# A change to a kernel

A Trainium2 kernel in Tile for eight cores. Each change is traced through the code before it is run; then its result is given, and at the end why.

## The inputs

From the reference program:

~~~python
kernel_name = 'mk_adaln_d1_jaxref_r4_f95c16'
~~~

The reference program's inputs, by name, type and shape, before any split over the cores:

~~~text
L0_attn_u: bfloat16 [1, 2048, 512]
L0_attn_in_proj_w: bfloat16 [2320, 512]
L0_attn_conv_w: bfloat16 [1280, 4]
L0_attn_conv_b: bfloat16 [1280]
L0_attn_dt_bias: bfloat16 [16]
L0_attn_A_log: bfloat16 [16]
L0_attn_D_skip: bfloat16 [16]
L0_attn_norm_w: bfloat16 [1024]
L0_attn_out_proj_w: bfloat16 [512, 1024]
L0_ffn_w_gate: bfloat16 [512, 2048]
L0_ffn_w_up: bfloat16 [512, 2048]
L0_ffn_w_down: bfloat16 [2048, 512]
L0_c: bfloat16 [1, 512]
L0_wmod: bfloat16 [512, 3072]
~~~

## The kernel

This version passes the check below.

~~~python
import numpy as np
import concourse.bass as bass
import concourse.tile as tile
from concourse import mybir
import ml_dtypes
BF = mybir.dt.bfloat16
F32 = mybir.dt.float32
AF = mybir.ActivationFunctionType
OP = mybir.AluOpType
ALL = [list(range(8))]
def input_shard_spec():
    return {"L0_wmod": (None, ("core_a", "core_b", "hbm"))}
def _consts():
    i = np.arange(128)
    ident = np.eye(128)
    neg = np.where(i[None, :] < i[:, None], -1e30, 0.0)
    q, a = i // 16, i % 16
    mk = ((a[:, None] == a[None, :]) & (q[:, None] < q[None, :])).astype(np.float64)
    id3 = np.zeros((128, 16))
    for h in range(16):
        id3[[h, 64 + h, 96 + h], h] = 1.0
    tri = (i[:, None] <= i[None, :]).astype(np.float64)
    cb = np.concatenate([ident, tri, neg, mk, id3], axis=1).astype(ml_dtypes.bfloat16)
    j8 = np.arange(8)
    aw = np.concatenate([q[None, :] < j8[:, None], j8[:, None] < j8[None, :]], axis=1).astype(np.float32)
    s3 = np.zeros((24, 8), np.float32)
    for r in range(8):
        s3[3 * r:3 * r + 3, r] = 1.0
    return cb, aw, s3
def kernel(tc, ins, outs):
    nc = tc.nc
    V, S, G, T, SP = nc.vector, nc.scalar, nc.gpsimd, nc.tensor, nc.sync
    u = ins["L0_attn_u"]
    w_in = ins["L0_attn_in_proj_w"]
    w_out = ins["L0_attn_out_proj_w"]
    out = outs[0]
    cbn, awn, s3n = _consts()
    cb_d = nc.inline_tensor(cbn, "const_bf")
    aw_d = nc.inline_tensor(awn, "const_aw")
    s3_d = nc.inline_tensor(s3n, "const_s3")
    nz_d = nc.inline_tensor(np.repeat((np.arange(8) != 0).astype(np.float32), 128).reshape(8, 128, 1), "const_nz")
    import contextlib
    es = contextlib.ExitStack()
    with es:
        cp = es.enter_context(tc.tile_pool(name="cp", bufs=1))
        ep_es = contextlib.ExitStack()
        ep = ep_es.enter_context(tc.tile_pool(name="ep", bufs=1, side="right"))
        pp = es.enter_context(tc.tile_pool(name="pp", bufs=6, space=bass.MemoryType.PSUM))
        pa = es.enter_context(tc.tile_pool(name="pa", bufs=2, space=bass.MemoryType.PSUM))
        def ps(dt=F32, n=512):
            return pp.tile([128, n], dt, tag="b", name="psb")
        def pacc():
            return pa.tile([128, 512], F32, tag="a", name="psa")
        es.enter_context(tc.manual_schedule())
        XTa = cp.tile([128, 8, 2, 128], BF, name="XTa")
        XTb = cp.tile([128, 8, 2, 128], BF, name="XTb")
        ZT = cp.tile([128, 8, 4, 128], BF, name="ZT")
        woT = cp.tile([128, 8, 512], BF, name="woT")
        mall = cp.tile([24, 384], F32, name="mall")
        dall = cp.tile([8, 16], F32, name="dall")
        Sx = cp.tile([128, 1024], BF, name="Sx")
        Pin = cp.tile([128, 1024], BF, name="Pin")
        every = cp.tile([128, 2, 8, 512], BF, name="every")
        cc = es.enter_context(tc.collective(
            replica_groups=ALL, sems=12,
            shared_outs=[t[:] for t in (XTa, XTb, ZT, woT, mall, dall, Sx, Pin, every)]))
        sem_i = [0]
        def bcast(dst, src, **pat):
            sem = cc.sems[sem_i[0]]
            sem_i[0] += 1
            inc = cc.remote_dma_broadcast_einops(dst, src, remote_sem=sem, **pat)
            cc.wait_inc(sem, inc, acquire=[dst])
        ccol = cp.tile([128, 4], BF, name="ccol")
        wm = cp.tile([128, 4, 384], BF, name="wm")
        cb = cp.tile([128, 528], BF, name="cb")
        ident, neg, mk, id3 = cb[:, 0:128], cb[:, 256:384], cb[:, 384:512], cb[:, 512:528]
        cwr = cp.tile([10, 512], BF, name="cwr")
        hv = cp.tile([128, 3, 16], BF, name="hv")
        wn = cp.tile([128, 4, 512], BF, name="wn")
        wnd = cp.tile([16, 512], BF, name="wnd")
        xm = cp.tile([128, 2, 512], BF, name="xm")
        xh = cp.tile([128, 512], BF, name="xh")
        nz = cp.tile([128, 1], F32, name="nz")
        s3 = cp.tile([24, 8], F32, name="s3")
        aw = cp.tile([8, 136], F32, name="aw")
        cbr = cp.tile([1, 1280], BF, name="cbr")
        nw = cp.tile([128, 1], BF, name="nw")
        won = cp.tile([128, 4, 128], BF, name="won")
        wg = cp.tile([128, 4, 2048], BF, name="wg")
        wu = cp.tile([128, 4, 2048], BF, name="wu")
        wd = cp.tile([128, 16, 512], BF, name="wd")
        SP.dma_start(cb[:, 0:128], cb_d[:, 0:128])
        SP.dma_start(cwr[:], ins["L0_attn_conv_w"][:, :].rearrange("(t p) k -> t (p k)", p=128))
        S.dma_start(ccol[:], ins["L0_c"][0, :].rearrange("(k p) -> p k", p=128))
        S.dma_start(wm[:], ins["L0_wmod"][:, :].rearrange("(k p) n -> p k n", p=128))
        S.preload_act_table_set("natural_log_exp_and_others")
        G.dma_start(s3[:], s3_d[:, :])
        G.dma_start(hv[:, 0, :], ins["L0_attn_dt_bias"][:].partition_broadcast(128))
        G.dma_start(hv[:, 1, :], ins["L0_attn_A_log"][:].partition_broadcast(128))
        G.dma_start(cb[:, 128:528], cb_d[:, 128:528])
        G.dma_start(hv[:, 2, :], ins["L0_attn_D_skip"][:].partition_broadcast(128))
        pid = SP.partition_id()
        V.memset(xh[:], 0.0)
        SP.dma_start(wn[:, 0, :], w_in[bass.ds(pid * 128 + 1024, 128), :])
        SP.dma_start(xm[:], u[0, bass.ds(pid * 256, 256), :].rearrange("(t p) d -> p t d", p=128))
        SP.dma_start(xh[0:3, :], u[0, bass.ds((pid * 256 + 2045) % 2048, 3), :])
        SP.dma_start(wn[:, 2:4, :], w_in[2048:2304, :].rearrange("(t p) k -> p t k", p=128))
        SP.dma_start(wnd[:], w_in[2304:2320, :])
        SP.dma_start(nz[:], nz_d[bass.ds(pid, 1), :, :].rearrange("a p o -> (a p) o"))
        SP.dma_start(wn[:, 1, :], w_in[bass.ds(pid * 128, 128), :])
        SP.dma_start(cbr[:], ins["L0_attn_conv_b"][:].unsqueeze(0))
        SP.dma_start(won[:], w_out[:, bass.ds(pid * 128, 128)].rearrange("(t p) k -> p t k", p=128))
        SP.dma_start(nw[:], ins["L0_attn_norm_w"][bass.ds(pid * 128, 128)].unsqueeze(1))
        SP.dma_start(aw[:], aw_d[:, :])
        M0 = ep.tile([128, 16, 256], BF, name="M0")
        wup = M0[:, 0:2, :].rearrange("p h l -> p (h l)")
        V.memset(wup, 0.0)
        epsc = cp.tile([128, 1], F32, name="epsc")
        V.memset(epsc[:], 1e-5)
        ones_bf = cp.tile([128, 128], BF, name="ones_bf")
        V.memset(ones_bf[:], 1.0)
        dA3 = cp.tile([128, 2, 128], F32, name="dA3")
        V.memset(dA3[:], 0.0)
        cf = ep.tile([128, 256], F32, name="cf")
        V.memset(cf[:, 128:256], 1.0)
        TRI, TRI1, ONES = cf[:, 0:256], cf[:, 0:128], cf[:, 128:256]
        pw = pacc()
        def warm(n):
            for _ in range(n):
                T.matmul(pw[:], wup[:, 0:128], wup, start=True, stop=True)
        diag = ep.tile([128, 40, 128], BF, name="diag")
        cwf = cp.tile([128, 10, 4], F32, name="cwf")
        warm(5)
        pcw = ps(BF, 1024)
        for k in range(4):
            T.transpose(pcw[:, k * 10:k * 10 + 10], cwr[:, k:512:4], ident[0:10, 0:10])
        V.tensor_copy(cwf[:].rearrange("p t k -> p k t"), pcw[:, 0:40].rearrange("p (k t) -> p k t", k=4))
        def mk_diag(i0, i1, eng=0):
            for i in range(i0, i1):
                w = cwf[:, i // 4, i % 4:i % 4 + 1]
                if eng == 0:
                    V.tensor_scalar(diag[:, i, :], ident, w, None, OP.mult)
                else:
                    S.activation(diag[:, i, :], ident, AF.Copy, scale=w)
        ce = cp.tile([128, 4], F32, name="ce")
        S.activation(ce[:], ccol[:], AF.Exp, scale=-1.0)
        mk_diag(0, 9, 1)
        V.tensor_scalar(ce[:], ce[:], 1.0, None, OP.add)
        mk_diag(32, 33)
        V.reciprocal(ce[:], ce[:])
        mk_diag(33, 34)
        scf = cp.tile([128, 4], F32, name="scf")
        sc = cp.tile([128, 4, 3], BF, name="sc")
        V.tensor_tensor(scf[:], ccol[:], ce[:], OP.mult)
        mk_diag(34, 35)
        V.tensor_copy(sc[:, :, 0], scf[:])
        mk_diag(35, 36)
        V.tensor_tensor(scf[:], scf[:], sc[:, :, 0], OP.subtract)
        mk_diag(36, 37)
        V.tensor_copy(sc[:, :, 1], scf[:])
        mk_diag(37, 38)
        V.tensor_tensor(scf[:], scf[:], sc[:, :, 1], OP.subtract)
        mk_diag(38, 39)
        V.tensor_copy(sc[:, :, 2], scf[:])
        mk_diag(39, 40)
        warm(3)
        pm_ = ps()
        for k in range(4):
            T.matmul(pm_[0:3, 0:384], sc[:, k, :], wm[:, k, :], start=(k == 0), stop=(k == 3))
        mrow = cp.tile([3, 384], F32, name="mrow")
        def w_transpose(src, m, dst, eng):
            p = ps(BF, 1024)
            for k in range(4):
                T.transpose(p[:, k * 128:k * 128 + m], src[:, k * 128:(k + 1) * 128], ident[0:m, 0:m])
            v = p[:, 0:512].rearrange("p (k m) -> p k m", k=4)[:, :, 0:m]
            if eng == 0:
                V.tensor_copy(dst, v)
            else:
                S.copy(dst, v)
        xTm = cp.tile([128, 4, 128], BF, name="xTm")
        zTm = cp.tile([128, 4, 128], BF, name="zTm")
        wTl = cp.tile([128, 4, 272], BF, name="wTl")
        S.copy(mrow[:], pm_[0:3, 0:384])
        bcast(mall[:], mrow[:], repeat="R p f -> S (R p) f")
        w_transpose(wn[:, 0, :], 128, xTm[:], 1)
        bcast(XTa[:], xTm[:, 0:2, :], repeat="R p k c -> S p R k c")
        bcast(XTb[:], xTm[:, 2:4, :], repeat="R p k c -> S p R k c")
        def rsqrt(dst, src, scale=1.0):
            S.activation(dst, src, AF.Ln, bias=epsc[:, 0:1], scale=scale)
            S.activation(dst, dst, AF.Exp, scale=-0.5)
        xs = [xm[:, 0, :], xm[:, 1, :], xh[:]]
        mv = cp.tile([128, 3, 2], F32, name="l1mv")
        rs1 = cp.tile([128, 3], F32, name="l1rs")
        st = cp.tile([128, 3, 6], F32, name="l1st")
        xns = [cp.tile([128, 512], BF, name="xn%d" % i) for i in range(3)]
        for i in range(2):
            V.bn_stats(st[:, i, :], xs[i])
            V.bn_aggr(mv[:, i, :], st[:, i, :])
        rsqrt(rs1[:, 0:2], mv[:, 0:2, 1])
        V.bn_stats(st[:, 2, :], xs[2])
        V.bn_aggr(mv[:, 2, :], st[:, 2, :])
        rsqrt(rs1[:, 2:3], mv[:, 2:3, 1])
        for i in range(3):
            V.tensor_scalar(xns[i][:], xs[i], mv[:, i, 0:1], rs1[:, i:i + 1], OP.subtract, OP.mult)
        w_transpose(wn[:, 2, :], 128, wTl[:, :, 0:128], 1)
        w_transpose(wn[:, 3, :], 128, wTl[:, :, 128:256], 0)
        w_transpose(wnd[:], 16, wTl[:, :, 256:272], 0)
        w_transpose(wn[:, 1, :], 128, zTm[:], 1)
        bcast(ZT[:], zTm[:], repeat="R p k c -> S p R k c")
        G.memset(wg[0:1, 0, 0:1], 0.0)
        SP.dma_start(wg[:], ins["L0_ffn_w_gate"][:, :].rearrange("(k p) i -> p k i", p=128))
        mk_diag(9, 13, 1)
        mk_diag(13, 16)
        negA = cp.tile([128, 16], F32, name="negA")
        S.activation(negA[:], hv[:, 1, :], AF.Exp)
        hT = ep.tile([128, 4, 260], BF, name="hT")
        mods = cp.tile([128, 24], F32, name="mods")
        modh = cp.tile([128, 8], F32, name="modh")
        ph = []
        for i in range(3):
            p = ps(BF, 1024)
            ph.append(p)
            for k in range(4):
                if i < 2:
                    T.transpose(p[:, k * 128:(k + 1) * 128], xns[i][:, k * 128:(k + 1) * 128], ident)
                else:
                    T.transpose(p[:, k * 4:k * 4 + 4], xns[i][0:4, k * 128:(k + 1) * 128], ident[0:4, 0:4])
        warm(3)
        p = ps()
        p3 = p[:, 0:24].rearrange("p (r i) -> p r i", i=3)
        for i in range(3):
            T.matmul(p3[:, :, i], mall[:, i * 128:(i + 1) * 128], s3[:], start=True, stop=True)
        warm(4)
        V.tensor_copy(mods[:], p[:, 0:24])
        sa, ca, ga = mods[:, 0:4], mods[:, 4:8], mods[:, 8:12]
        sb_, cb_, gb = mods[:, 12:16], mods[:, 16:20], mods[:, 20:24]
        V.tensor_scalar(ca, ca, 1.0, None, OP.add)
        for k in range(4):
            V.tensor_scalar(hT[:, k, 4:132], ph[0][:, k * 128:(k + 1) * 128], ca[:, k:k + 1], sa[:, k:k + 1], OP.mult, OP.add)
            S.activation(hT[:, k, 132:260], ph[1][:, k * 128:(k + 1) * 128], AF.Identity, bias=sa[:, k:k + 1], scale=ca[:, k:k + 1])
        V.tensor_scalar(modh[:], mods[:, 0:8], nz[:, 0:1], None, OP.mult)
        hh_ = hT[:, :, 1:4]
        V.tensor_tensor(hh_, ph[2][:, 0:16].rearrange("p (k c) -> p k c", c=4)[:, :, 0:3],
                        modh[:, 4:8].unsqueeze(2).to_broadcast([128, 4, 3]), OP.mult)
        V.tensor_tensor(hh_, hh_, modh[:, 0:4].unsqueeze(2).to_broadcast([128, 4, 3]), OP.add)
        pd = ps()
        for tt in range(2):
            for k in range(4):
                T.matmul(pd[:, tt * 16:tt * 16 + 16], hT[:, k, 4 + tt * 128:4 + (tt + 1) * 128],
                         wTl[:, k, 256:272], start=(k == 0), stop=(k == 3))
        dtr = cp.tile([128, 2, 16], F32, name="dtr")
        dt = cp.tile([128, 2, 16], F32, name="dt")
        tmp = cp.tile([128, 2, 16], F32, name="tmpdt")
        V.tensor_tensor(dtr[:], pd[:, 0:32].rearrange("p (t h) -> p t h", t=2),
                        hv[:, 0, :].unsqueeze(1).to_broadcast([128, 2, 16]), OP.add)
        V.scalar_tensor_tensor(tmp[:], dtr[:], -1.0, dtr[:], OP.mult, OP.min)
        S.activation(tmp[:], tmp[:], AF.Exp)
        S.activation(tmp[:], tmp[:], AF.Ln, bias=1.0)
        xbc = ep.tile([128, 10, 260], BF, name="xbc")
        def proj_xbc(t, eng):
            p = ps()
            for k in range(4):
                if t >= 8:
                    w = wTl[:, k, (t - 8) * 128:(t - 7) * 128]
                else:
                    w = (XTa, XTb)[k // 2][:, t, k % 2, :]
                T.matmul(p[:, 0:259], w, hT[:, k, 1:260], start=(k == 0), stop=(k == 3))
            if eng == 0:
                V.tensor_copy(xbc[:, t, 1:260], p[:, 0:259])
            else:
                S.copy(xbc[:, t, 1:260], p[:, 0:259])
        proj_xbc(8, 1)
        proj_xbc(9, 1)
        proj_xbc(0, 1)
        V.tensor_copy(TRI1, cb[:, 128:256])
        V.scalar_tensor_tensor(dt[:], dtr[:], 0.0, tmp[:], OP.max, OP.add)
        dA = cp.tile([128, 3, 16], F32, name="dA")
        V.scalar_tensor_tensor(dA[:, 0:2], dt[:], -1.0, negA[:].unsqueeze(1).to_broadcast([128, 2, 16]), OP.mult, OP.mult)
        V.tensor_tensor(dA[:, 2], dA[:, 0], dA[:, 1], OP.add)
        for o in (0, 64, 96):
            V.tensor_copy(dA3[:, :, o:o + 16], dA[:, 0:2])
        proj_xbc(1, 0)
        pde = ps()
        T.matmul(pde[:, 0:32], TRI1, dA[:, 0:2].rearrange("p t h -> p (t h)"), start=True, stop=True)
        T.matmul(pde[:, 16:48].rearrange("p (t h) -> p t h", t=2), ONES, dA[:, 0:3:2], start=False, stop=True, skip_group_check=True)
        pcs = ps()
        T.matmul(pcs[:, 0:256], dA3[:, 0, :], TRI, start=True, stop=True)
        T.matmul(pcs[:, 128:256], dA3[:, 1, :], TRI1, start=False, stop=True, skip_group_check=True)
        dtot = cp.tile([1, 16], F32, name="dtot")
        V.tensor_copy(dtot[:], pde[0:1, 32:48])
        bcast(dall[:], dtot[:], repeat="R p f -> S (R p) f")
        G.memset(wu[0:1, 0, 0:1], 0.0)
        SP.dma_start(wu[:], ins["L0_ffn_w_up"][:, :].rearrange("(k p) i -> p k i", p=128))
        cst = cp.tile([128, 3, 16], F32, name="cst")
        V.tensor_copy(cst[:], pde[:, 0:48].rearrange("p (t h) -> p t h", t=3))
        dec = cp.tile([128, 2, 16], F32, name="dec")
        V.tensor_tensor(dec[:], cst[:, 2:3].to_broadcast([128, 2, 16]), cst[:, 0:2], OP.subtract)
        lnd = cp.tile([128, 2, 16], F32, name="lnd")
        V.tensor_scalar(lnd[:], dt[:], 1e-30, None, OP.max)
        S.activation(dec[:], dec[:], AF.Exp)
        S.activation(lnd[:], lnd[:], AF.Ln)
        wdec = cp.tile([128, 2, 16], BF, name="wdec")
        V.tensor_tensor(wdec[:], dt[:], dec[:], OP.mult)
        V.tensor_tensor(lnd[:], lnd[:], cst[:, 0:2], OP.subtract)
        cs3 = cp.tile([128, 256], BF, name="cs3")
        r1 = cp.tile([128, 256], F32, name="r1")
        ecs = cp.tile([16, 256], BF, name="ecs")
        S.activation(ecs[:], pcs[0:16, 0:256], AF.Exp)
        V.tensor_copy(cs3[:], pcs[:, 0:256])
        V.tensor_tensor(r1[:], pcs[:, 0:256], cs3[:], OP.subtract)
        V.tensor_copy(cs3[64:128, :], r1[64:128, :])
        V.tensor_tensor(cs3[96:128, :], r1[96:128, :], cs3[96:128, :], OP.subtract)
        cbf = cp.tile([128, 2], F32, name="cbf")
        def conv_cm(t, dst):
            p = ps()
            for k in range(4):
                T.matmul(p[:, 0:256], diag[:, t * 4 + k, :], xbc[:, t, 1 + k:257 + k], start=(k == 0), stop=(k == 3))
            S.activation(dst, p[:, 0:256], AF.Silu, bias=cbf[:, t - 8:t - 7])
        def conv_tm(ts, tt, dst):
            n = len(ts) * 128
            p = ps()
            T.matmul(p[:, 0:n], ones_bf[0:1, :], cbr[:, ts[0] * 128:ts[0] * 128 + n], start=True, stop=True)
            for i, t in enumerate(ts):
                for k in range(4):
                    o = 1 + k + tt * 128
                    T.matmul(p[:, i * 128:(i + 1) * 128], xbc[:, t, o:o + 128], diag[:, t * 4 + k, :],
                             start=False, stop=True, skip_group_check=True)
            S.activation(dst, p[:, 0:n], AF.Silu)
        BT = cp.tile([128, 256], BF, name="BT")
        CT = cp.tile([128, 256], BF, name="CT")
        Bt = cp.tile([128, 2, 128], BF, name="Bt")
        X = ep.tile([128, 2, 1024], BF, name="X")
        Xw = ep.tile([128, 2, 1024], BF, name="Xw")
        XD = ep.tile([128, 2, 1024], BF, name="XD")
        def bc(a, n=64, h=16):
            return a.unsqueeze(2).to_broadcast([128, h, n])
        M1 = ep.tile([128, 16, 128], BF, name="M1")
        CBs = cp.tile([128, 384], BF, name="CBs")
        sz = ep.tile([128, 8, 256], BF, name="sz")
        sel2 = cp.tile([16, 8, 128], BF, name="sel2")
        def sel(h):
            return id3[:, h:h + 1].to_broadcast([128, 128])
        def seg0(i):
            p = ps()
            p3 = p[:].rearrange("p (h l) -> p h l", h=2)
            for j in range(2):
                T.matmul(p3[:, j, :], sel(2 * i + j), cs3[:], start=(j == 0), stop=True, skip_group_check=True)
            T.matmul(p3[:, :, 0:128], ident, neg.unsqueeze(1).to_broadcast([128, 2, 128]), start=False, stop=True, skip_group_check=True)
            for j in range(2):
                h = 2 * i + j
                S.activation(M0[:, h, :], p3[:, j, :], AF.Exp, bias=lnd[:, 0, h:h + 1])
        def mcb(b):
            hh = slice(4 * b, 4 * b + 4)
            V.tensor_tensor(M0[:, hh], M0[:, hh], CBs[:, 0:256].unsqueeze(1).to_broadcast([128, 4, 256]), OP.mult)
            V.tensor_tensor(M1[:, hh], M1[:, hh], CBs[:, 256:384].unsqueeze(1).to_broadcast([128, 4, 128]), OP.mult)
        def seg1(i):
            p = ps()
            p3 = p[:].rearrange("p (h l) -> p h l", h=4)
            for j in range(4):
                T.matmul(p3[:, j, :], sel(4 * i + j), cs3[:, 128:256], start=(j == 0), stop=True, skip_group_check=True)
            T.matmul(p3, ident, neg.unsqueeze(1).to_broadcast([128, 4, 128]), start=False, stop=True, skip_group_check=True)
            for j in range(4):
                h = 4 * i + j
                S.activation(M1[:, h, :], p3[:, j, :], AF.Exp, bias=lnd[:, 1, h:h + 1])
        Ay = cp.tile([128, 8, 256], BF, name="Ay")
        Gz = cp.tile([128, 8, 256], BF, name="Gz")
        def ydiag(b):
            p = ps()
            p3 = p[:].rearrange("p (c l) -> p c l", c=2)
            for c in range(2):
                t = 2 * b + c
                for tt in range(2):
                    T.matmul(p3[:, c, tt * 128:(tt + 1) * 128], XD[:, tt, t * 128:(t + 1) * 128], ident,
                             start=(c == 0 and tt == 0), stop=True, skip_group_check=True)
            for c in range(2):
                for e in range(2):
                    h = 4 * b + 2 * c + e
                    T.matmul(p3[e * 64:e * 64 + 64, c, :], X[:, 0, h * 64:h * 64 + 64], M0[:, h, :],
                             start=False, stop=True, skip_group_check=True)
                    T.matmul(p3[e * 64:e * 64 + 64, c, 128:256], X[:, 1, h * 64:h * 64 + 64], M1[:, h, :],
                             start=False, stop=True, skip_group_check=True)
            V.tensor_tensor(Ay[:, 2 * b:2 * b + 2, :], p3, sz[:, 2 * b:2 * b + 2, :], OP.mult)
        def gz(b):
            p = ps()
            p3 = p[:].rearrange("p (c l) -> p c l", c=2)
            for c in range(2):
                t = 2 * b + c
                T.matmul(p3[:, c, :], sel2[:, t, :], ecs[:], start=True, stop=True)
            V.tensor_tensor(Gz[:, 2 * b:2 * b + 2, :], p3, sz[:, 2 * b:2 * b + 2, :], OP.mult)
        def conv_b():
            p = ps()
            for tt in range(2):
                v = p[:, tt * 128:(tt + 1) * 128]
                T.matmul(v, ones_bf[0:1, :], cbr[:, 1024:1152], start=(tt == 0), stop=True, skip_group_check=True)
                for k in range(4):
                    o = 1 + k + tt * 128
                    T.matmul(v, xbc[:, 8, o:o + 128], diag[:, 32 + k, :], start=False, stop=True, skip_group_check=True)
            S.activation(Bt[:].rearrange("p t c -> p (t c)"), p[:, 0:256], AF.Silu)
        def conv_x(half, tt):
            xs_ = X[:, tt, half * 512:(half + 1) * 512]
            conv_tm(list(range(half * 4, half * 4 + 4)), tt, xs_)
            hs_ = slice(half * 8, half * 8 + 8)
            x3 = xs_.rearrange("p (h c) -> p h c", c=64)
            sl = slice(half * 512, (half + 1) * 512)
            V.tensor_tensor(Xw[:, tt, sl].rearrange("p (h c) -> p h c", c=64), x3, bc(wdec[:, tt, hs_], h=8), OP.mult)
            G.tensor_tensor(XD[:, tt, sl].rearrange("p (h c) -> p h c", c=64), x3, bc(hv[:, 2, hs_], h=8), OP.mult)
        def clip_gate(x, shape, nm):
            m = cp.tile(shape, F32, name=nm)
            V.scalar_tensor_tensor(m[:], x, -1.0, x, OP.mult, OP.max)
            V.tensor_scalar(m[:], m[:], 0.25, None, OP.max)
            s = cp.tile(shape, F32, name=nm + "s")
            V.tensor_scalar(s[:], x, 0.0, 2.0, OP.is_ge, OP.mult)
            V.scalar_tensor_tensor(m[:], s[:], -1.0, m[:], OP.add, OP.mult)
            return m
        proj_xbc(2, 0)
        seg1(0)
        proj_xbc(3, 0)
        seg1(1)
        mk_diag(16, 22)
        proj_xbc(4, 0)
        seg1(2)
        mk_diag(22, 27)
        proj_xbc(5, 0)
        seg1(3)
        mk_diag(27, 32)
        proj_xbc(6, 0)
        seg0(0)
        proj_xbc(7, 0)
        seg0(1)
        dm = cp.tile([8, 8, 16], F32, name="dm")
        V.tensor_tensor(dm[:], dall[:].unsqueeze(1).to_broadcast([8, 8, 16]),
                        aw[:, 128:136].unsqueeze(2).to_broadcast([8, 8, 16]), OP.mult)
        pl = ps()
        T.matmul(pl[:, 0:128], aw[:, 0:128], dm[:].rearrange("j r h -> j (r h)"), start=True, stop=True)
        coef = cp.tile([128, 8, 16], BF, name="coef")
        S.activation(coef[:], pl[:, 0:128].rearrange("p (r h) -> p r h", r=8), AF.Exp)
        Wp = ep.tile([128, 16, 8, 16], BF, name="Wp")
        G.tensor_tensor(Wp[:], coef[:].rearrange("p r h -> p h r").unsqueeze(3).to_broadcast([128, 16, 8, 16]),
                        mk.rearrange("p (r a) -> p r a", r=8).unsqueeze(1).to_broadcast([128, 16, 8, 16]), OP.mult)
        gac = clip_gate(ga, [128, 4], "gac")
        for t in range(4):
            V.tensor_scalar(won[:, t, :], won[:, t, :], gac[:, t:t + 1], None, OP.mult)
        nwf = cp.tile([128, 1], F32, name="nwf")
        V.tensor_copy(nwf[:], nw[:])
        seg0(2)
        wom = cp.tile([128, 512], BF, name="wom")
        p = ps(BF, 1024)
        for t in range(4):
            T.transpose(p[:, t * 128:(t + 1) * 128], won[:, t, :], ident)
        V.tensor_scalar(wom[:], p[:, 0:512], nwf[:, 0:1], None, OP.mult)
        bcast(woT[:], wom[:], repeat="R p f -> S p R f")
        p = ps()
        for i in range(2):
            T.matmul(p[:, i:i + 1], cbr[0:1, 1024 + i * 128:1152 + i * 128], ones_bf[0:1, 0:1], start=True, stop=True)
        V.tensor_copy(cbf[:], p[:, 0:2])
        seg0(3)
        V.tensor_scalar(cb_, cb_, 1.0, None, OP.add)
        gbc = clip_gate(gb, [128, 4], "gbc")
        gbB = cp.tile([128, 4, 128], BF, name="gbB")
        V.tensor_copy(gbB[:], gbc[:].unsqueeze(2).to_broadcast([128, 4, 128]))
        V.tensor_copy(sel2[:].rearrange("p t (a b) -> p (t a) b", a=2), ident[0:16, 0:16].unsqueeze(2).to_broadcast([16, 16, 64]))
        p = ps()
        for k in range(4):
            T.matmul(p[:, k * 128:(k + 1) * 128], gbB[:, k, :], ident, start=True, stop=True)
        gbr = cp.tile([128, 512], F32, name="gbr")
        V.tensor_copy(gbr[:], p[:])
        for i in range(4, 8):
            seg0(i)
        S.preload_act_table_set("silu_and_others")
        conv_b()
        conv_x(0, 0)
        conv_x(0, 1)
        conv_x(1, 0)
        conv_x(1, 1)
        Ssb = cp.tile([128, 1024], BF, name="Ssb")
        def zproj(b):
            p = ps()
            for t in (2 * b, 2 * b + 1):
                for k in range(4):
                    T.matmul(p[:, (t % 2) * 256:(t % 2) * 256 + 256], ZT[:, t, k, :], hT[:, k, 4:260], start=(k == 0), stop=(k == 3))
            S.activation(sz[:, 2 * b:2 * b + 2, :], p[:].rearrange("p (c l) -> p c l", c=2), AF.Silu)
        def state(half):
            p = ps()
            for tt in range(2):
                T.matmul(p[:], Bt[:, tt, :], Xw[:, tt, half * 512:(half + 1) * 512], start=(tt == 0), stop=(tt == 1))
            V.tensor_copy(Ssb[:, half * 512:(half + 1) * 512], p[:])
        conv_cm(8, BT[:])
        state(0)
        conv_cm(9, CT[:])
        state(1)
        bcast(Sx[:], Ssb[:], rearrange="R (S a) f -> S (R a) f")
        p = ps()
        T.matmul(p[:, 0:256], BT[:, 0:128], CT[:], start=True, stop=True)
        T.matmul(p[:, 256:384], BT[:, 128:256], CT[:, 128:256], start=True, stop=True)
        V.tensor_copy(CBs[:], p[:, 0:384])
        Pb = Ssb
        def prefix(half, eng):
            p = ps()
            for j in range(8):
                h = half * 8 + j
                T.matmul(p[:, j * 64:(j + 1) * 64], Wp[:, h, :, :].rearrange("p r a -> p (r a)"),
                         Sx[:, h * 64:(h + 1) * 64], start=True, stop=True, skip_group_check=True)
            o = Pb[:, half * 512:(half + 1) * 512]
            if eng == 0:
                V.tensor_copy(o, p[:])
            else:
                S.copy(o, p[:])
        zproj(0)
        mcb(0)
        zproj(1)
        gz(0)
        mcb(1)
        ydiag(0)
        prefix(0, 1)
        prefix(1, 0)
        bcast(Pin[:], Pb[:], rearrange="R (S a) f -> S (R a) f")
        G.memset(wd[0:1, 0, 0:1], 0.0)
        SP.dma_start(wd[:].rearrange("p (g j) d -> p g j d", j=4),
                     ins["L0_ffn_w_down"][:, :].rearrange("(g p j) d -> p g j d", p=128, j=4))
        zproj(2)
        zproj(3)
        S.preload_act_table_set("natural_log_exp_and_others")
        gz(1)
        ydiag(1)
        mcb(2)
        gz(2)
        ydiag(2)
        mcb(3)
        gz(3)
        ydiag(3)
        for i in range(16):
            G.tensor_tensor(wd[:, i, :], wd[:, i, :], gbr[:], OP.mult)
        y = cp.tile([128, 8, 256], BF, name="y")
        y2 = sz
        rms = cp.tile([128, 2], F32, name="rms")
        x2 = cp.tile([128, 2, 512], F32, name="x2")
        hT2 = cp.tile([128, 4, 256], BF, name="hT2")
        mv2 = cp.tile([128, 2, 2], F32, name="l2mv")
        rs2 = cp.tile([128, 2], F32, name="l2rs")
        st2 = cp.tile([128, 2, 6], F32, name="l2st")
        po = [None, None]
        def y_tile(tt):
            tk = slice(tt * 128, (tt + 1) * 128)
            for b in range(2):
                p = ps()
                p3 = p[:].rearrange("p (c l) -> p c l", c=4)
                for c in range(4):
                    t = 4 * b + c
                    T.matmul(p3[:, c, :], Pin[:, t * 128:(t + 1) * 128], CT[:, tk], start=True, stop=True)
                yb = y[:, 4 * b:4 * b + 4, tk]
                V.tensor_tensor(yb, p3, Gz[:, 4 * b:4 * b + 4, tk], OP.mult)
                V.tensor_tensor(yb, yb, Ay[:, 4 * b:4 * b + 4, tk], OP.add)
        pm = [None, None]
        def sq_tile(tt):
            tk = slice(tt * 128, (tt + 1) * 128)
            pm[tt] = ps()
            for b in range(2):
                S.activation(y2[:, 4 * b:4 * b + 4, tk], y[:, 4 * b:4 * b + 4, tk], AF.Square)
        def o_tile(tt):
            tk = slice(tt * 128, (tt + 1) * 128)
            po[tt] = ps()
            for b in range(2):
                for t in range(4 * b, 4 * b + 4):
                    T.matmul(po[tt][:], y[:, t, tk], woT[:, t, :], start=(t == 0), stop=(t == 7))
                for t in range(4 * b, 4 * b + 4):
                    T.matmul(pm[tt][:, 0:1], y2[:, t, tk], ones_bf[:, 0:1], start=(t == 0), stop=(t == 7))
            rsqrt(rms[:, tt:tt + 1], pm[tt][:, 0:1], scale=1.0 / 1024)
        def x2_tile(tt):
            V.scalar_tensor_tensor(x2[:, tt, :], po[tt][:], rms[:, tt:tt + 1], xm[:, tt, :], OP.mult, OP.add)
            V.bn_stats(st2[:, tt, :], x2[:, tt, :])
            V.bn_aggr(mv2[:, tt, :], st2[:, tt, :])
            rsqrt(rs2[:, tt:tt + 1], mv2[:, tt, 1:2])
            V.tensor_scalar(xns[tt][:], x2[:, tt, :], mv2[:, tt, 0:1], rs2[:, tt:tt + 1], OP.subtract, OP.mult)
        def h2_tile(tt):
            p = ps(BF, 1024)
            for k in range(4):
                T.transpose(p[:, k * 128:(k + 1) * 128], xns[tt][:, k * 128:(k + 1) * 128], ident)
            for k in range(4):
                d = hT2[:, k, tt * 128:(tt + 1) * 128]
                if k < 2:
                    V.tensor_scalar(d, p[:, k * 128:(k + 1) * 128], cb_[:, k:k + 1], sb_[:, k:k + 1], OP.mult, OP.add)
                else:
                    S.activation(d, p[:, k * 128:(k + 1) * 128], AF.Identity, bias=sb_[:, k:k + 1], scale=cb_[:, k:k + 1])
        y_tile(0)
        sq_tile(0)
        o_tile(0)
        y_tile(1)
        sq_tile(1)
        x2_tile(0)
        o_tile(1)
        h2_tile(0)
        ep_es.close()
        wk = es.enter_context(tc.tile_pool(name="wk", bufs=2, side="right", reuse_waits="tile"))
        lp = es.enter_context(tc.tile_pool(name="lp", bufs=1, side="right", reuse_waits="tile"))
        hs = lp.tile([128, 2, 16, 128], BF, name="hs")
        fin = lp.tile([128, 2, 512], BF, name="fin")
        fo = lp.tile([128, 2, 512], F32, name="fo")
        def gu_mm(tt, g):
            tk = slice(tt * 128, (tt + 1) * 128)
            r = []
            for w in (wg, wu):
                p = ps()
                for j in range(4):
                    c0 = g * 512 + j
                    for k in range(4):
                        T.matmul(p[:, j * 128:(j + 1) * 128], w[:, k, c0:c0 + 509:4], hT2[:, k, tk],
                                 start=(k == 0), stop=(k == 3))
                r.append(p[:].rearrange("p (j l) -> p j l", j=4))
            return r
        pair = {}
        def front(tt, g, pgu):
            i = g % 2
            if i == 0:
                pair[tt, g // 2] = tuple(wk.tile([128, 2, 4, 128], BF, name=n) for n in ("h", "sg", "ub"))
            h, sg, ub = pair[tt, g // 2]
            S.activation(sg[:, i], pgu[0], AF.Silu)
            S.copy(ub[:, i], pgu[1])
            V.tensor_tensor(h[:, i], ub[:, i], sg[:, i], OP.mult)
            S.activation(sg[:, i], h[:, i], AF.Abs)
        def back(tt, g, n):
            h, a, _ = pair[tt, g // 2]
            h, a = h[:, g % 2:g % 2 + n], a[:, g % 2:g % 2 + n]
            c1 = wk.tile([128, 2, 3, 128], BF, name="c1")[:, 0:n]
            c2 = wk.tile([128, 2, 2, 128], BF, name="c2")[:, 0:n]
            c3 = wk.tile([128, 2, 128], BF, name="c3")[:, 0:n]
            V.tensor_tensor(c1, a[:, :, 0:3], a[:, :, 1:4], OP.is_ge)
            V.tensor_tensor(c2, a[:, :, 0:2], a[:, :, 2:4], OP.is_ge)
            V.tensor_tensor(c3, a[:, :, 0], a[:, :, 3], OP.is_ge)
            w = wk.tile([128, 2, 4, 128], BF, name="w")[:, 0:n]
            V.tensor_tensor(w[:, :, 0:2], c1[:, :, 0:2], c2, OP.add)
            V.tensor_tensor(w[:, :, 2:4], c1[:, :, 1:3], c2, OP.add)
            V.tensor_tensor(w[:, :, 0:4:3], w[:, :, 0:4:3], c3.unsqueeze(2).to_broadcast([128, n, 2, 128]), OP.add)
            V.tensor_tensor(w[:, :, 1:3], w[:, :, 1:3], c1[:, :, 0:3:2], OP.subtract)
            hv_ = hs[:, tt].rearrange("p (g j) l -> p g j l", j=4)
            for j, (op, thr) in enumerate([(OP.is_ge, 2.0), (OP.is_ge, 1.0), (OP.is_le, 0.0), (OP.is_le, 1.0)]):
                V.scalar_tensor_tensor(hv_[:, g:g + n, j], w[:, :, j], thr, h[:, :, j], op, OP.mult)
        def down(tt, gs, acc, c=slice(0, 512)):
            for g in gs:
                for j in range(4):
                    i = g * 4 + j
                    T.matmul(acc[:, c], hs[:, tt, i, :], wd[:, i, c], start=(i == 0), stop=(i == 15), skip_group_check=True)
        def finish(tt, acc, c=slice(0, 512)):
            V.tensor_tensor(fin[:, tt, c], acc[:, c], x2[:, tt, c], OP.add)
            bcast(every[:, tt, :, c], fin[:, tt, c], repeat="R p f -> S p R f")
            SP.dma_start(out[0, :, c].rearrange("(r t p) d -> t p r d", r=8, p=128)[tt], every[:, tt, :, c])
        acc = [pacc(), pacc()]
        S.preload_act_table_set("silu_and_others")
        p00 = gu_mm(0, 0)
        x2_tile(1)
        p01 = gu_mm(0, 1)
        h2_tile(1)
        front(0, 0, p00)
        front(0, 1, p01)
        front(0, 2, gu_mm(0, 2))
        back(0, 0, 2)
        front(0, 3, gu_mm(0, 3))
        front(1, 0, gu_mm(1, 0))
        back(0, 2, 2)
        front(1, 1, gu_mm(1, 1))
        down(0, [0, 1], acc[0])
        front(1, 2, gu_mm(1, 2))
        back(1, 0, 2)
        down(0, [2, 3], acc[0])
        front(1, 3, gu_mm(1, 3))
        finish(0, acc[0])
        back(1, 2, 1)
        back(1, 3, 1)
        down(1, [0, 1, 2], acc[1])
        for c in (slice(0, 256), slice(256, 512)):
            down(1, [3], acc[1], c)
            finish(1, acc[1], c)
~~~

## The check

Each version is built for the chip and then run in the instruction-level simulator with its race detector on. The run must end, and the outputs must be finite and agree with the reference within bounds. A version can fail by a data race, a semaphore race, a deadlock, NaN or inf, wrong values, a read of memory that it has not written, or a refusal by the build. The simulator fills memory that was never written with NaN and refuses most reads of bytes that still belong to an earlier tile. Tile gives a tile its slot at its first write; tiles of one tag take their slots in the order in which the code first writes them, while other ready work may be reordered; a deadlock over slots is found when the kernel is built.

## Change 1, to the kernel above

~~~diff
--- before.py
+++ after.py
@@ -225,7 +225,7 @@
                     T.transpose(p[:, k * 128:(k + 1) * 128], xns[i][:, k * 128:(k + 1) * 128], ident)
                 else:
                     T.transpose(p[:, k * 4:k * 4 + 4], xns[i][0:4, k * 128:(k + 1) * 128], ident[0:4, 0:4])
-        warm(3)
+        warm(2)
         p = ps()
         p3 = p[:, 0:24].rearrange("p (r i) -> p r i", i=3)
         for i in range(3):
@@ -311,21 +311,17 @@
         V.tensor_copy(cs3[64:128, :], r1[64:128, :])
         V.tensor_tensor(cs3[96:128, :], r1[96:128, :], cs3[96:128, :], OP.subtract)
         cbf = cp.tile([128, 2], F32, name="cbf")
-        def conv_cm(t, dst):
-            p = ps()
-            for k in range(4):
-                T.matmul(p[:, 0:256], diag[:, t * 4 + k, :], xbc[:, t, 1 + k:257 + k], start=(k == 0), stop=(k == 3))
-            S.activation(dst, p[:, 0:256], AF.Silu, bias=cbf[:, t - 8:t - 7])
-        def conv_tm(ts, tt, dst):
+        def conv_cm(t, v):
+            for k in range(4):
+                T.matmul(v, diag[:, t * 4 + k, :], xbc[:, t, 1 + k:257 + k], start=(k == 0), stop=True, skip_group_check=True)
+        def conv_tm(ts, tt, p):
             n = len(ts) * 128
-            p = ps()
             T.matmul(p[:, 0:n], ones_bf[0:1, :], cbr[:, ts[0] * 128:ts[0] * 128 + n], start=True, stop=True)
             for i, t in enumerate(ts):
                 for k in range(4):
                     o = 1 + k + tt * 128
                     T.matmul(p[:, i * 128:(i + 1) * 128], xbc[:, t, o:o + 128], diag[:, t * 4 + k, :],
                              start=False, stop=True, skip_group_check=True)
-            S.activation(dst, p[:, 0:n], AF.Silu)
         BT = cp.tile([128, 256], BF, name="BT")
         CT = cp.tile([128, 256], BF, name="CT")
         Bt = cp.tile([128, 2, 128], BF, name="Bt")
@@ -387,18 +383,12 @@
                 t = 2 * b + c
                 T.matmul(p3[:, c, :], sel2[:, t, :], ecs[:], start=True, stop=True)
             V.tensor_tensor(Gz[:, 2 * b:2 * b + 2, :], p3, sz[:, 2 * b:2 * b + 2, :], OP.mult)
-        def conv_b():
-            p = ps()
-            for tt in range(2):
-                v = p[:, tt * 128:(tt + 1) * 128]
-                T.matmul(v, ones_bf[0:1, :], cbr[:, 1024:1152], start=(tt == 0), stop=True, skip_group_check=True)
-                for k in range(4):
-                    o = 1 + k + tt * 128
-                    T.matmul(v, xbc[:, 8, o:o + 128], diag[:, 32 + k, :], start=False, stop=True, skip_group_check=True)
-            S.activation(Bt[:].rearrange("p t c -> p (t c)"), p[:, 0:256], AF.Silu)
-        def conv_x(half, tt):
+        def x_mm(half, tt, p):
+            conv_tm(list(range(half * 4, half * 4 + 4)), tt, p)
+            return p
+        def x_out(half, tt, p):
             xs_ = X[:, tt, half * 512:(half + 1) * 512]
-            conv_tm(list(range(half * 4, half * 4 + 4)), tt, xs_)
+            S.activation(xs_, p[:], AF.Silu)
             hs_ = slice(half * 8, half * 8 + 8)
             x3 = xs_.rearrange("p (h c) -> p h c", c=64)
             sl = slice(half * 512, (half + 1) * 512)
@@ -413,19 +403,19 @@
             V.scalar_tensor_tensor(m[:], s[:], -1.0, m[:], OP.add, OP.mult)
             return m
         proj_xbc(2, 0)
+        proj_xbc(3, 0)
+        proj_xbc(4, 0)
         seg1(0)
-        proj_xbc(3, 0)
+        proj_xbc(5, 0)
         seg1(1)
         mk_diag(16, 22)
-        proj_xbc(4, 0)
+        proj_xbc(6, 0)
         seg1(2)
         mk_diag(22, 27)
-        proj_xbc(5, 0)
+        proj_xbc(7, 0)
         seg1(3)
         mk_diag(27, 32)
-        proj_xbc(6, 0)
         seg0(0)
-        proj_xbc(7, 0)
         seg0(1)
         dm = cp.tile([8, 8, 16], F32, name="dm")
         V.tensor_tensor(dm[:], dall[:].unsqueeze(1).to_broadcast([8, 8, 16]),
@@ -443,6 +433,7 @@
         nwf = cp.tile([128, 1], F32, name="nwf")
         V.tensor_copy(nwf[:], nw[:])
         seg0(2)
+        x00 = x_mm(0, 0, pacc())
         wom = cp.tile([128, 512], BF, name="wom")
         p = ps(BF, 1024)
         for t in range(4):
@@ -454,6 +445,7 @@
             T.matmul(p[:, i:i + 1], cbr[0:1, 1024 + i * 128:1152 + i * 128], ones_bf[0:1, 0:1], start=True, stop=True)
         V.tensor_copy(cbf[:], p[:, 0:2])
         seg0(3)
+        x01 = x_mm(0, 1, pacc())
         V.tensor_scalar(cb_, cb_, 1.0, None, OP.add)
         gbc = clip_gate(gb, [128, 4], "gbc")
         gbB = cp.tile([128, 4, 128], BF, name="gbB")
@@ -464,14 +456,34 @@
             T.matmul(p[:, k * 128:(k + 1) * 128], gbB[:, k, :], ident, start=True, stop=True)
         gbr = cp.tile([128, 512], F32, name="gbr")
         V.tensor_copy(gbr[:], p[:])
-        for i in range(4, 8):
-            seg0(i)
+        seg0(4)
+        pb = ps()
+        for tt in range(2):
+            v = pb[:, tt * 128:(tt + 1) * 128]
+            T.matmul(v, ones_bf[0:1, :], cbr[:, 1024:1152], start=(tt == 0), stop=True, skip_group_check=True)
+            for k in range(4):
+                o = 1 + k + tt * 128
+                T.matmul(v, xbc[:, 8, o:o + 128], diag[:, 32 + k, :], start=False, stop=True, skip_group_check=True)
+        conv_cm(8, pb[:, 256:512])
+        seg0(5)
+        pc = ps()
+        conv_cm(9, pc[:, 0:256])
+        x10 = x_mm(1, 0, ps())
+        seg0(6)
+        seg0(7)
         S.preload_act_table_set("silu_and_others")
-        conv_b()
-        conv_x(0, 0)
-        conv_x(0, 1)
-        conv_x(1, 0)
-        conv_x(1, 1)
+        S.activation(BT[:], pb[:, 256:512], AF.Silu, bias=cbf[:, 0:1])
+        S.activation(CT[:], pc[:, 0:256], AF.Silu, bias=cbf[:, 1:2])
+        S.activation(Bt[:].rearrange("p t c -> p (t c)"), pb[:, 0:256], AF.Silu)
+        x11 = x_mm(1, 1, ps())
+        x_out(0, 0, x00)
+        x_out(0, 1, x01)
+        p = ps()
+        T.matmul(p[:, 0:256], BT[:, 0:128], CT[:], start=True, stop=True)
+        T.matmul(p[:, 256:384], BT[:, 128:256], CT[:, 128:256], start=True, stop=True)
+        x_out(1, 0, x10)
+        V.tensor_copy(CBs[:], p[:, 0:384])
+        x_out(1, 1, x11)
         Ssb = cp.tile([128, 1024], BF, name="Ssb")
         def zproj(b):
             p = ps()
@@ -483,16 +495,12 @@
             p = ps()
             for tt in range(2):
                 T.matmul(p[:], Bt[:, tt, :], Xw[:, tt, half * 512:(half + 1) * 512], start=(tt == 0), stop=(tt == 1))
-            V.tensor_copy(Ssb[:, half * 512:(half + 1) * 512], p[:])
-        conv_cm(8, BT[:])
+            S.copy(Ssb[:, half * 512:(half + 1) * 512], p[:])
         state(0)
-        conv_cm(9, CT[:])
+        mcb(0)
+        zproj(0)
         state(1)
         bcast(Sx[:], Ssb[:], rearrange="R (S a) f -> S (R a) f")
-        p = ps()
-        T.matmul(p[:, 0:256], BT[:, 0:128], CT[:], start=True, stop=True)
-        T.matmul(p[:, 256:384], BT[:, 128:256], CT[:, 128:256], start=True, stop=True)
-        V.tensor_copy(CBs[:], p[:, 0:384])
         Pb = Ssb
         def prefix(half, eng):
             p = ps()
@@ -505,27 +513,25 @@
                 V.tensor_copy(o, p[:])
             else:
                 S.copy(o, p[:])
-        zproj(0)
-        mcb(0)
+        mcb(1)
         zproj(1)
         gz(0)
-        mcb(1)
+        zproj(2)
         ydiag(0)
+        mcb(2)
+        zproj(3)
         prefix(0, 1)
-        prefix(1, 0)
+        gz(1)
+        prefix(1, 1)
         bcast(Pin[:], Pb[:], rearrange="R (S a) f -> S (R a) f")
         G.memset(wd[0:1, 0, 0:1], 0.0)
         SP.dma_start(wd[:].rearrange("p (g j) d -> p g j d", j=4),
                      ins["L0_ffn_w_down"][:, :].rearrange("(g p j) d -> p g j d", p=128, j=4))
-        zproj(2)
-        zproj(3)
         S.preload_act_table_set("natural_log_exp_and_others")
-        gz(1)
         ydiag(1)
-        mcb(2)
+        mcb(3)
         gz(2)
         ydiag(2)
-        mcb(3)
         gz(3)
         ydiag(3)
         for i in range(16):
@@ -559,17 +565,21 @@
         def o_tile(tt):
             tk = slice(tt * 128, (tt + 1) * 128)
             po[tt] = ps()
-            for b in range(2):
-                for t in range(4 * b, 4 * b + 4):
+            def om(ts):
+                for t in ts:
                     T.matmul(po[tt][:], y[:, t, tk], woT[:, t, :], start=(t == 0), stop=(t == 7))
-                for t in range(4 * b, 4 * b + 4):
-                    T.matmul(pm[tt][:, 0:1], y2[:, t, tk], ones_bf[:, 0:1], start=(t == 0), stop=(t == 7))
+            om(range(6))
+            for t in range(8):
+                T.matmul(pm[tt][:, 0:1], y2[:, t, tk], ones_bf[:, 0:1], start=(t == 0), stop=(t == 7))
+            om(range(6, 8))
             rsqrt(rms[:, tt:tt + 1], pm[tt][:, 0:1], scale=1.0 / 1024)
-        def x2_tile(tt):
+        def x2_stt(tt):
             V.scalar_tensor_tensor(x2[:, tt, :], po[tt][:], rms[:, tt:tt + 1], xm[:, tt, :], OP.mult, OP.add)
+        def x2_stat(tt):
             V.bn_stats(st2[:, tt, :], x2[:, tt, :])
             V.bn_aggr(mv2[:, tt, :], st2[:, tt, :])
             rsqrt(rs2[:, tt:tt + 1], mv2[:, tt, 1:2])
+        def x2_norm(tt):
             V.tensor_scalar(xns[tt][:], x2[:, tt, :], mv2[:, tt, 0:1], rs2[:, tt:tt + 1], OP.subtract, OP.mult)
         def h2_tile(tt):
             p = ps(BF, 1024)
@@ -583,14 +593,20 @@
                     S.activation(d, p[:, k * 128:(k + 1) * 128], AF.Identity, bias=sb_[:, k:k + 1], scale=cb_[:, k:k + 1])
         y_tile(0)
         sq_tile(0)
+        y_tile(1)
         o_tile(0)
-        y_tile(1)
         sq_tile(1)
-        x2_tile(0)
+        x2_stt(0)
+        x2_stat(0)
         o_tile(1)
+        x2_stt(1)
+        x2_norm(0)
+        warm(4)
         h2_tile(0)
+        x2_stat(1)
+        x2_norm(1)
         ep_es.close()
-        wk = es.enter_context(tc.tile_pool(name="wk", bufs=2, side="right", reuse_waits="tile"))
+        wk = es.enter_context(tc.tile_pool(name="wk", bufs=3, side="right", reuse_waits="tile"))
         lp = es.enter_context(tc.tile_pool(name="lp", bufs=1, side="right", reuse_waits="tile"))
         hs = lp.tile([128, 2, 16, 128], BF, name="hs")
         fin = lp.tile([128, 2, 512], BF, name="fin")
@@ -607,33 +623,30 @@
                                  start=(k == 0), stop=(k == 3))
                 r.append(p[:].rearrange("p (j l) -> p j l", j=4))
             return r
-        pair = {}
+        unit = {}
         def front(tt, g, pgu):
-            i = g % 2
-            if i == 0:
-                pair[tt, g // 2] = tuple(wk.tile([128, 2, 4, 128], BF, name=n) for n in ("h", "sg", "ub"))
-            h, sg, ub = pair[tt, g // 2]
-            S.activation(sg[:, i], pgu[0], AF.Silu)
-            S.copy(ub[:, i], pgu[1])
-            V.tensor_tensor(h[:, i], ub[:, i], sg[:, i], OP.mult)
-            S.activation(sg[:, i], h[:, i], AF.Abs)
-        def back(tt, g, n):
-            h, a, _ = pair[tt, g // 2]
-            h, a = h[:, g % 2:g % 2 + n], a[:, g % 2:g % 2 + n]
-            c1 = wk.tile([128, 2, 3, 128], BF, name="c1")[:, 0:n]
-            c2 = wk.tile([128, 2, 2, 128], BF, name="c2")[:, 0:n]
-            c3 = wk.tile([128, 2, 128], BF, name="c3")[:, 0:n]
-            V.tensor_tensor(c1, a[:, :, 0:3], a[:, :, 1:4], OP.is_ge)
-            V.tensor_tensor(c2, a[:, :, 0:2], a[:, :, 2:4], OP.is_ge)
-            V.tensor_tensor(c3, a[:, :, 0], a[:, :, 3], OP.is_ge)
-            w = wk.tile([128, 2, 4, 128], BF, name="w")[:, 0:n]
-            V.tensor_tensor(w[:, :, 0:2], c1[:, :, 0:2], c2, OP.add)
-            V.tensor_tensor(w[:, :, 2:4], c1[:, :, 1:3], c2, OP.add)
-            V.tensor_tensor(w[:, :, 0:4:3], w[:, :, 0:4:3], c3.unsqueeze(2).to_broadcast([128, n, 2, 128]), OP.add)
-            V.tensor_tensor(w[:, :, 1:3], w[:, :, 1:3], c1[:, :, 0:3:2], OP.subtract)
-            hv_ = hs[:, tt].rearrange("p (g j) l -> p g j l", j=4)
+            u_ = unit[tt, g] = tuple(wk.tile([128, 4, 128], BF, name=n) for n in ("h", "sg", "ub"))
+            S.activation(u_[1][:], pgu[0], AF.Silu)
+            S.copy(u_[2][:], pgu[1])
+        def mid(tt, g):
+            h, sg, ub = unit[tt, g]
+            V.tensor_tensor(h[:], ub[:], sg[:], OP.mult)
+            S.activation(sg[:], h[:], AF.Abs)
+        def back(tt, g):
+            h, a, _ = unit[tt, g]
+            c1 = wk.tile([128, 3, 128], BF, name="c1")
+            c2 = wk.tile([128, 2, 128], BF, name="c2")
+            c3 = wk.tile([128, 128], BF, name="c3")
+            w = wk.tile([128, 4, 128], BF, name="w")
+            V.tensor_tensor(c1[:], a[:, 0:3], a[:, 1:4], OP.is_ge)
+            V.tensor_tensor(c2[:], a[:, 0:2], a[:, 2:4], OP.is_ge)
+            V.tensor_tensor(c3[:], a[:, 0], a[:, 3], OP.is_ge)
+            V.tensor_tensor(w[:, 0:2], c1[:, 0:2], c2[:], OP.add)
+            V.tensor_tensor(w[:, 2:4], c1[:, 1:3], c2[:], OP.add)
+            V.tensor_tensor(w[:, 0:4:3], w[:, 0:4:3], c3[:].unsqueeze(1).to_broadcast([128, 2, 128]), OP.add)
+            V.tensor_tensor(w[:, 1:3], w[:, 1:3], c1[:, 0:3:2], OP.subtract)
             for j, (op, thr) in enumerate([(OP.is_ge, 2.0), (OP.is_ge, 1.0), (OP.is_le, 0.0), (OP.is_le, 1.0)]):
-                V.scalar_tensor_tensor(hv_[:, g:g + n, j], w[:, :, j], thr, h[:, :, j], op, OP.mult)
+                V.scalar_tensor_tensor(hs[:, tt, g * 4 + j], w[:, j], thr, h[:, j], op, OP.mult)
         def down(tt, gs, acc, c=slice(0, 512)):
             for g in gs:
                 for j in range(4):
@@ -644,27 +657,27 @@
             bcast(every[:, tt, :, c], fin[:, tt, c], repeat="R p f -> S p R f")
             SP.dma_start(out[0, :, c].rearrange("(r t p) d -> t p r d", r=8, p=128)[tt], every[:, tt, :, c])
         acc = [pacc(), pacc()]
+        q = {}
+        q[0, 0] = gu_mm(0, 0)
+        q[0, 1] = gu_mm(0, 1)
+        h2_tile(1)
         S.preload_act_table_set("silu_and_others")
-        p00 = gu_mm(0, 0)
-        x2_tile(1)
-        p01 = gu_mm(0, 1)
-        h2_tile(1)
-        front(0, 0, p00)
-        front(0, 1, p01)
-        front(0, 2, gu_mm(0, 2))
-        back(0, 0, 2)
-        front(0, 3, gu_mm(0, 3))
-        front(1, 0, gu_mm(1, 0))
-        back(0, 2, 2)
-        front(1, 1, gu_mm(1, 1))
-        down(0, [0, 1], acc[0])
-        front(1, 2, gu_mm(1, 2))
-        back(1, 0, 2)
-        down(0, [2, 3], acc[0])
-        front(1, 3, gu_mm(1, 3))
+        front(0, 0, q[0, 0])
+        mid(0, 0)
+        order = [(t, g) for t in range(2) for g in range(4)]
+        plan = {(1, 1): (0, [0, 1]), (1, 2): (0, [2])}
+        for i in range(1, 8):
+            k = order[i]
+            if k not in q:
+                q[k] = gu_mm(*k)
+            if k in plan:
+                down(plan[k][0], plan[k][1], acc[0])
+            front(*k, q[k])
+            mid(*k)
+            back(*order[i - 1])
+        down(0, [3], acc[0])
         finish(0, acc[0])
-        back(1, 2, 1)
-        back(1, 3, 1)
+        back(1, 3)
         down(1, [0, 1, 2], acc[1])
         for c in (slice(0, 256), slice(256, 512)):
             down(1, [3], acc[1], c)
~~~

### Trace

1. The diff in order.
- `warm(3)` becomes `warm(2)` before the `mods` matmuls: fewer writes to `pw` (tag "a").
- `conv_cm` and `conv_tm` lose their `ps()` and their activation; the caller now supplies the PSUM view.
- `conv_b` and `conv_x` become inline code with `x_mm` and `x_out`.
- The `proj_xbc` calls from 3 on move earlier among the `seg1`/`seg0` calls.
- `x00 = x_mm(0, 0, pacc())` follows `seg0(2)` and `x01 = x_mm(0, 1, pacc())` follows `seg0(3)`: two new tag "a" tiles.
- `pb`, `pc`, `x10` and `x11` come from tag "b"; the Silu calls and the CB matmuls move.
- `state` evacuates through ScalarE; `zproj`, `mcb`, `gz` and `prefix` are reordered.
- `o_tile` interleaves differently; `x2_tile` is split in three; a new `warm(4)` precedes `h2_tile(0)`.
- `wk` goes to 3 buffers, with per-group tiles; `front`, `mid`, `back` and the final loop are new.

2. The early warm count. `warm` only runs `T.matmul(pw[:], wup[:, 0:128], wup, start=True, stop=True)`, and nothing reads `pw`. One matmul fewer changes no value.

3. The shared bank in `pb`. Columns 0:256 hold the Bt convolution, 256:512 the BT convolution. `conv_cm(8, pb[:, 256:512])` opens with `start=True`. Does that destroy Bt? The Trainium skill's PSUM page states that the first-matmul flag clears written bits over the bank, not data. The Bt sums are complete by then, and their columns get no further matmul; columns 256:512 overwrite at k=0 and add at k=1..3. The values survive. Within Bt, only tt=0 starts; tt=1 finds clear bits and overwrites. This closes.

4. Producers for the early convolutions. `x_mm(0, 0)` reads `xbc` tiles 0..3 and diag 0..15. `mk_diag(0, 9, 1)`, `mk_diag(9, 13, 1)` and `mk_diag(13, 16)` precede it, as do `proj_xbc(0..3)`. `x10` reads diag 16..31, filled by the three `mk_diag` calls ending at 32, and tiles 4..7 are projected by then. `cbf` is copied before `seg0(3)`, ahead of its use as bias. All are written first.

5. Tag "b", six slots. Around the convolutions, `pb`, `pc`, `x10`, `x11` and the CB tile make five long-lived tiles; each `seg0` tile is drained by its own Exp. With `pb`, `pc` and `x10` held, `seg0(6)` and `seg0(7)` make five. In the tail, `x2_stt(1)` drains `po[1]` before `gu_mm(0, 0)`; the two `gu_mm` calls take four and `h2_tile(1)` one, five again. Tag "b" has room.

6. Tag "a", two slots: `pa = ... bufs=2`, and `pacc` always uses `tag="a"`. The tiles in first-write order:
- `pw`, first written by `warm(5)`: one slot.
- `x00`, written by `x_mm(0, 0, pacc())`: the other slot.
- `x01`, written by `x_mm(0, 1, pacc())`: a third tile.
- `acc[0]` and `acc[1]`, written in `down`.

Which earlier tile is free when `x01` is first written? Before the change, `pw` had its last access in the `warm(4)` before `V.tensor_copy(mods[:], p[:, 0:24])`, long before any other tag "a" tile was written. Now the tail contains

`x2_norm(0)` / `warm(4)` / `h2_tile(0)`

and that `warm(4)` writes the same `pw`. A tile's release depends on all its accessors, so `pw` holds its slot until after `x2_norm(0)` in the text.

7. Could `x00` free its slot instead? Its only reader is `S.activation(xs_, p[:], AF.Silu)` in `x_out(0, 0, x00)`. In written order that call stands after `x01 = x_mm(0, 1, pacc())`, after the `pb` and `pc` matmuls, and behind the ScalarE activations `S.activation(BT[:], pb[:, 256:512], ...)` and the two following. On TensorE the `pb` matmuls stand behind the `x01` matmuls. With order kept, the chain is: `x01` waits for `x00`'s reader; that reader sits on ScalarE behind the BT activation; BT waits for the `pb` matmuls; those sit on TensorE behind `x01`. That closes a cycle.

The `pw` branch closes as well: `warm(4)` is on TensorE after everything that consumes X, including the part from `x01`.

8. Could reordering break the cycle? The `x00` Silu needs only the `x00` matmuls, so a scheduler free to hoist it past the `seg0(4)` to `seg0(7)` Exps, the table preload and the BT, CT and Bt activations could free that slot. The kernel, however, enters `tc.manual_schedule()` and places ACT table preloads between phases by hand, which suggests that the written order of each engine is kept. The body of that call is not printed. With written order, neither occupant of tag "a" can be released before `x01` is written.

9. The rest of the recurrence. `Ssb` is now written by `S.copy` on ScalarE, which may read PSUM. `mcb(0)` follows the `CBs` copy, `gz(b)` and `ydiag(b)` follow `zproj(b)`, and `mcb(3)` precedes `ydiag(3)`. `prefix` rewrites `Ssb` after the Sx broadcast, with that dependence tracked as before. Nothing fails here.

10. The tail. `o_tile` still starts `po` at t=0 and stops at t=7; `pm` is a separate tile, hence a separate bank. `warm(4)` reads `wup`, a view of `M0`, which holds finite masked data by then and is still open before `ep_es.close()`. `y_tile(1)` ahead of `o_tile(0)` needs only Pin, CT, Gz and Ay.

11. The FFN units. Per `wk` buffer: 3 × 1024 + 768 + 512 + 256 + 1024 = 5632 bytes, times 3 = 16896, against 2 × 11264 = 22528 before, so space shrinks. In the loop, at i=1 `front(0, 1)` runs and then `back(0, 0)`; at i=4 `front(1, 0)` then `back(0, 3)`; at i=7 `front(1, 3)` then `back(1, 2)`, with `back(1, 3)` last. At most two units are live in three slots. `down(0, [0, 1])` runs at i=5, after `back(0, 3)` at i=4. Broadcast semaphores remain 11 of 12.

12. Weighing. Arithmetic, banks in tag "b", space and order of producers hold. The decisive place is tag "a": three tiles overlap in two slots because the late `warm(4)` extends `pw` across `x00` and `x01`. The forecast is a slot deadlock found at build; the remaining doubt is whether the scheduler would hoist the `x00` Silu.

Verdict before the run: it deadlocks (chance of passing: 14 in 100).

### Result

The version deadlocked.

~~~text
concourse.bass_interp.DeadlockException: Deadlock detected!
Tile psa_597 (needed by I-598, InstMatmult from kernel.py::319) is waiting for a slot of tag 'a' of pool 'pa' (bufs=2); all of that tag's slots are held by psa_172, psa_560.
If the tiles on a line above must be live at the same time, raise bufs= for their tag or give some of them another tag.
Core 0, ins I-599, InstMatmult from kernel.py::323 deadlocked waiting for instruction I-598, InstMatmult from kernel.py::319 to start in instruction I-599
Core 0, ins I-600, InstMatmult from kernel.py::323 deadlocked waiting for instruction I-598, InstMatmult from kernel.py::319 to start in instruction I-600
Core 0, ins I-600, InstMatmult from kernel.py::323 deadlocked waiting for instruction I-599, InstMatmult from kernel.py::323 to start in instruction I-600
Core 0, ins I-601, InstMatmult from kernel.py::323 deadlocked waiting for instruction I-600, InstMatmult from kernel.py::323 to start in instruction I-601
Core 0, ins I-604, InstMatmult from kernel.py::323 deadlocked waiting for instruction I-602, InstMatmult from kernels/tile_own_d
~~~

## Trying a fix

Step 6 found this fault: `psa_172` is `pw`, `psa_560` is `x00`, and the waiting `psa_597` is `x01`, whose ones matmul is I-598. The late `warm(4)` needs a tile of its own, so that `pw` ends before the convolutions.

~~~diff
--- before.py
+++ after.py
@@ -126,5 +126,5 @@
         TRI, TRI1, ONES = cf[:, 0:256], cf[:, 0:128], cf[:, 128:256]
         pw = pacc()
-        def warm(n):
+        def warm(n, pw=pw):
             for _ in range(n):
                 T.matmul(pw[:], wup[:, 0:128], wup, start=True, stop=True)
@@ -602,5 +602,5 @@
         x2_stt(1)
         x2_norm(0)
-        warm(4)
+        warm(4, pacc())
         h2_tile(0)
         x2_stat(1)
~~~

`pw` now ends with the `warm(4)` before `mods`, so `x00` and `x01` fill the two slots of tag "a". Both are drained by `x_out` before the late warm tile is written; that tile then ends before `acc[0]` and `acc[1]` need both slots. No bank is added and all late warm matmuls remain. The main risk is a fault in the reordered convolutions or FFN units that the deadlock hid; tag "b" still counts within six. Chance of passing: 88 in 100.

The patched version passed the check.

The run confirms that the deadlock is gone and that no second fault stood behind it; the patched version was not run on a chip. The patch cures the fault and keeps the late `warm(4)` and both early convolutions. It gives up no part of the change. Another place to mend is `x01 = x_mm(0, 1, pacc())`, which could take its tile from `ps()`; no run tested that.

## Why change 1 failed

The rule that decides the case: Tile gives a tile its slot at its first write, and a third tile of a tag with `bufs=2` waits until a holder is released, which comes after its last accessor. `pw = pacc()` stands outside `warm`, so every plain call writes one tile. The original kernel was protected because its last `warm` came before any other tag "a" tile was written.

On a chip. The build stops while the instructions are being ordered, so no program exists and nothing reaches a chip.

The trace in hindsight. The forecast was right. Steps 6 and 7 decided it, and they hold: the late `warm(4)` keeps `pw` in its slot, and the `x00` Silu sits behind work that waits for `x01`. The recounts of step 11 hold too: 5632 bytes per `wk` buffer, 16896 against 22528 in total, 11 of 12 semaphores. Step 8 leaned on a guess, that `tc.manual_schedule()`, whose body is not printed, keeps the written order on each engine; the deadlock shows that the `x00` Silu was not hoisted to free the slot. The trace named no second fault, and the patched version showed none.

To carry over. When a change adds a late write to a long-lived scratch tile, or new tiles to its tag, list every tile of that tag from first write to last access and compare the overlap with `bufs`, following on each engine what must run before a holder can be released.
